# A change to a kernel

A Trainium2 kernel in raw Bass. Each change is traced through the code before it is run; then its result is given, and at the end why.

## The inputs

From the reference program:

~~~python
kernel_name = 'mk_adaln_ffn_d1_seqx_r8_f71a4a'
_drawn_inputs = setup_inputs
def setup_inputs(seed: int=0):
    np.random.seed(seed)
    _w = jnp.asarray
    def _rec_inputs():
        import jax
        import jax.numpy as jnp
        _rk = jax.random.key(seed)
        x = -8.015e-05 + 0.9999 * jax.random.normal(jax.random.fold_in(_rk, 1), (128, 32, 256), jnp.float32)
        _lenS = 32 - jax.random.randint(jax.random.fold_in(_rk, 7), (128,), 0, max(1, 32 // 4) + 1, jnp.int32)
        _lenS2 = 32 - jax.random.randint(jax.random.fold_in(_rk, 8), (128,), 0, max(1, 32 // 4) + 1, jnp.int32)
        cond_1024 = 0.00191187 + 0.999416 * jax.random.normal(jax.random.fold_in(_rk, 11), (128, 128), jnp.float32)
        return (x, cond_1024)
    x, cond_1024 = _rec_inputs()
    def _L0_cond_setup():
        import jax, jax.numpy as jnp
        import numpy as np
        B, N, V_DIM, Q_DIM = (32, 100, 256, 128)
        key = jax.random.key(seed)
        k1, k2, k3, k4 = jax.random.split(key, 4)
        v = jax.random.normal(k1, (B, N, V_DIM), dtype=jnp.float32)
        q = jax.random.normal(k2, (B, Q_DIM), dtype=jnp.float32)
        W3 = jax.random.normal(k3, (Q_DIM, V_DIM), dtype=jnp.float32) * (1.0 / np.sqrt(Q_DIM))
        b3 = jnp.zeros((V_DIM,), dtype=jnp.float32)
        W2 = jax.random.normal(k4, (V_DIM, V_DIM), dtype=jnp.float32) * (1.0 / np.sqrt(V_DIM))
        b2 = jnp.zeros((V_DIM,), dtype=jnp.float32)
        return {'v': v, 'q': q, 'W3': W3, 'b3': b3, 'W2': W2, 'b2': b2}
    _L0_cond_all = _L0_cond_setup()
    _L0_cond_in = {k: v for k, v in _L0_cond_all.items() if k in ('W3', 'b3', 'W2', 'b2')}
    del _L0_cond_all
    def _L0_ffn_setup():
        import jax, jax.numpy as jnp
        import numpy as np
        D_MODEL = 256
        HIDDEN = int(2 * D_MODEL * 4 / 3)
        def ternary_quant(w):
            s = jnp.mean(jnp.abs(w))
            q = jnp.clip(jnp.round(w / s), -1.0, 1.0) * s
            return w + jax.lax.stop_gradient(q - w)
        key = jax.random.key(seed)
        k0, k1, k2, k3 = jax.random.split(key, 4)
        x = jax.random.normal(k0, (4, 512, D_MODEL), dtype=jnp.float32)
        std_in = 1.0 / np.sqrt(D_MODEL)
        std_h = 1.0 / np.sqrt(HIDDEN)
        w1 = jax.random.uniform(k1, (HIDDEN, D_MODEL), jnp.float32, -std_in, std_in)
        w3 = jax.random.uniform(k2, (HIDDEN, D_MODEL), jnp.float32, -std_in, std_in)
        w2 = jax.random.uniform(k3, (D_MODEL, HIDDEN), jnp.float32, -std_h, std_h)
        return {'x': x, 'w1': w1, 'w3': w3, 'w2': w2}
    _L0_ffn_all = _L0_ffn_setup()
    _L0_ffn_in = {k: v for k, v in _L0_ffn_all.items() if k in ('w1', 'w3', 'w2')}
    del _L0_ffn_all
    return {'x': x, 'cond_1024': cond_1024, 'L0_cond_W3': _L0_cond_in['W3'], 'L0_cond_b3': _L0_cond_in['b3'], 'L0_cond_W2': _L0_cond_in['W2'], 'L0_cond_b2': _L0_cond_in['b2'], 'L0_ffn_w1': _L0_ffn_in['w1'], 'L0_ffn_w3': _L0_ffn_in['w3'], 'L0_ffn_w2': _L0_ffn_in['w2']}
def setup_inputs(seed=0):
    import zlib
    import numpy as np
    out = dict(_drawn_inputs(seed))
    spreads = {'L0_cond_b3': (0.0, 0.1), 'L0_cond_b2': (0.0, 0.8)}
    factors = {}
    for name, (base, spread) in spreads.items():
        noise = np.random.default_rng([zlib.crc32(name.encode()), seed]).standard_normal(out[name].shape)
        drawn = base * np.exp(spread * noise) if base else spread * noise
        out[name] = jnp.asarray(drawn.astype(out[name].dtype))
    for name, factor in factors.items():
        out[name] = (out[name] * factor).astype(out[name].dtype)
    return out
~~~

## The kernel

This version passes the check below.

~~~python
from contextlib import ExitStack
import concourse.bass as bass
from concourse import mybir
F32 = mybir.dt.float32
F32R = mybir.dt.float32r
BF16 = mybir.dt.bfloat16
ALU = mybir.AluOpType
ACT = mybir.ActivationFunctionType
AX = mybir.AxisListType
P = 128
WARM_UP = 5
BANK = 512
def adaln_ternary_ffn_kernel(nc, x, cond, W3, b3, W2, b2, w1, w3, w2, out):
    B, S, D = x.shape
    Q = cond.shape[1]
    H = w1.shape[0]
    DC = D // P
    HC = H // P
    HR = H - HC * P
    HR2 = 64
    RM = HR2 + HR
    W2_HALF = (HC + 1) // 2
    STEPS = HC + 1
    PARTS = [range(0, 2), range(2, STEPS)]
    LOADED = STEPS // 2
    GT = BANK
    NG = B * S // GT
    TT = GT // P
    HALVES = 2
    NH = NG * HALVES
    HT = GT // HALVES
    HB = HT // S
    HTT = TT // HALVES
    AHEAD = 2
    EARLY = AHEAD * HALVES
    SUMMED = (1, 2)
    NCT = 4
    SUM_AT = range(STEPS + 2, (NG - 1) * STEPS, STEPS)
    FIRST_OUT = 5
    TURNED = range(NG - 1)
    NC = 4
    BT = 32
    QB = P // BT
    QF = HALVES * HB
    HTB = HT // BT
    W_COUNT = float(H * D)
    assert B == P and Q == P and HR <= HR2 and RM <= P and NG == 8 and HT % S == 0 and DC == 2 and STEPS == 6 and EARLY == 4 and S == BT and len(SUM_AT) == NG - AHEAD
    x_v = x.rearrange("b s d -> (b s) d").rearrange("(g t p) d -> g p t d", t=TT, p=P)
    x_b = x.rearrange("b s d -> (b s) d").rearrange("(n b t) (c q e) -> n q t c b e", b=HTB, t=BT, c=DC, e=BT)
    out_b = out.rearrange("b s d -> (b s) d").rearrange("(g b t) (c q e) -> g q t c b e", b=GT // BT, t=BT, c=DC, e=BT)
    out_v = out.rearrange("b s d -> (b s) d").rearrange("(g t p) d -> g p t d", t=TT, p=P)
    with ExitStack() as ctx:
        def sb(name, shape, dt):
            return ctx.enter_context(nc.sbuf_tensor(name, shape, dt))
        def sem(name):
            return ctx.enter_context(nc.semaphore(name))
        cond_sb = sb("cond_sb", [P, Q], F32)
        b_rows = sb("b_rows", [2 * DC, P], F32)
        condT = sb("condT", [P, B], F32)
        b_cols = sb("b_cols", [P, 2 * DC], F32)
        b3_col = [b_cols[:, c:c + 1] for c in range(DC)]
        b2_col = [b_cols[:, DC + c:DC + c + 1] for c in range(DC)]
        W3_sb = sb("W3_sb", [P, D], F32)
        W2_sb = sb("W2_sb", [P, DC, D], F32)
        qT = sb("qT", [P, NH, DC, HB], F32)
        w1_sb = sb("w1_sb", [P, STEPS, D], F32)
        w3_sb = sb("w3_sb", [P, STEPS, D], F32)
        w2_sb = sb("w2_sb", [P, DC, H], F32)
        w1_t = sb("w1_t", [P, STEPS, D], BF16)
        w3_t = sb("w3_t", [P, STEPS, D], BF16)
        w2_t = sb("w2_t", [P, DC, H], BF16)
        abs_sums = sb("abs_sums", [P, 3, 2], F32)
        scales = sb("scales", [P, 3], F32)
        limits = sb("limits", [P, 3], F32)
        inverse = sb("inverse", [P, 3], F32)
        checked = sb("checked", [P, 3], F32)
        out_scale = sb("out_scale", [P, 1], F32)
        T13 = sb("T13", [P, DC, 2 * HC * P + 2 * HR2], F32R)
        T2 = sb("T2", [P, STEPS, D], F32R)
        ident = sb("ident", [P, P], F32)
        ident16 = sb("ident16", [P, P], BF16)
        ones = sb("ones", [P, P], F32)
        mix = sb("mix", [P, P], F32)
        warm = sb("warm", [P, 1], F32)
        xo = sb("xo", [P, AHEAD + 1, TT, D], F32)
        sizes = [sb(f"size{k}", [P, n], F32) for k, n in enumerate((STEPS * D, STEPS * D, DC * H))]
        xb = sb("xb", [P, NH, DC, HT], F32)
        turned = sb("turned", [P, 2, DC, GT], F32)
        xT = sb("xT", [P, 2, DC, HT], F32)
        vsum = sb("vsum", [P, 2, DC * HB], F32)
        y = sb("y", [P, 2, DC, HT], F32)
        x1 = sb("x1", [P, 2, DC, HT], F32)
        ct = sb("ct", [P, NCT, DC, HT], F32)
        c_hi = sb("c_hi", [P, NC, DC, GT], F32R)
        c_lo = sb("c_lo", [P, NC, DC, GT], F32R)
        silu = sb("silu", [P, 2, GT], F32)
        gf = sb("gf", [P, 3, GT], F32)
        g_hi = [sb(f"g_hi{j}", [P, GT], F32R) for j in range(HC)]
        g_lo = [sb(f"g_lo{j}", [P, GT], F32R) for j in range(HC)]
        g_rest = sb("g_rest", [P, GT], F32R)
        bank = ctx.enter_context(nc.psum_tensor("bank", [P, 8, BANK], F32))
        h1 = [bank[:, 2 * s, :] for s in range(2)]
        h3 = [bank[:, 2 * s + 1, :] for s in range(2)]
        o = [bank[:, 4 + b, :].rearrange("p (t d) -> p t d", t=2) for b in range(TT // 2)]
        o_turned = [bank[:, 4 + c, :] for c in range(DC)]
        o_last = bank[:, 6, 0:D]
        condT_ps = bank[:, 4, 0:B]
        b_cols_ps = bank[:, 3, 0:2 * DC]
        q_first_ps = bank[:, 5, 0:DC * QF].rearrange("p (c b) -> p c b", c=DC)
        q_rest_ps = bank[:, 4, 0:DC * (B - QF)].rearrange("p (c b) -> p c b", c=DC)
        sums_ps = [bank[:, b, 0:2] for b in (4, 5, 7)]
        w13_ps = [[bank[:, 2 + k + 2 * part, :].bitcast(BF16)[:, 0:DC * len(PARTS[part]) * P]
                   .rearrange("p (c n) -> p c n", c=DC) for part in range(2)] for k in range(2)]
        w2_ps = [bank[:, 4 + b, :].bitcast(BF16) for b in range(2)]
        def mixed_of(n):
            return bank[:, (6, 0, 2, 0)[n], :]
        def z_of(n):
            b = (7, 1, 7, 6)[n] if n < EARLY else (7, 6)[n % 2]
            return bank[:, b, :].rearrange("p (c n) -> p c n", c=DC)
        got_cond, got_W3, got_b = sem("got_cond"), sem("got_W3"), sem("got_b")
        got_W2 = [sem(f"got_W2_{k}") for k in range(DC)]
        got_w1, got_w3 = [[sem(f"got_w{k}_{part}") for part in range(2)] for k in (1, 3)]
        got_w2 = sem("got_w2")
        got_first = [sem(f"got_first{t}") for t in range(HTT)]
        got_half = [sem(f"got_half{n}") for n in range(1, EARLY)]
        got_blocks = [sem(f"got_blocks{n}") for n in range(NH)]
        got_group = sem("got_group")
        stored = sem("stored")
        turned_stored = [sem(f"turned_stored{s}") for s in range(2)]
        added = sem("added")
        const_ready = sem("const_ready")
        zeroed = sem("zeroed")
        mix_ready = sem("mix_ready")
        first_part_done = sem("first_part_done")
        condT_done, condT_copied = sem("condT_done"), sem("condT_copied")
        b_cols_done, b_cols_copied = sem("b_cols_done"), sem("b_cols_copied")
        q_done, q_ready, q_rest_ready = sem("q_done"), sem("q_ready"), sem("q_rest_ready")
        abs_done, sums_done, limit_done = sem("abs_done"), sem("sums_done"), sem("limit_done")
        scale_step = sem("scale_step")
        first_abs_done = sem("first_abs_done")
        ternary_done = [sem(f"ternary_done{k}") for k in range(3)]
        checked_done = sem("checked_done")
        first_hi_done, early_hi_done, early_lo_done = sem("first_hi_done"), sem("early_hi_done"), sem("early_lo_done")
        wT_done = sem("wT_done")
        part_done = [sem("w1_part_done"), sem("w3_part_done")]
        T1_copied, T3_copied, T2_copied = sem("T1_copied"), sem("T3_copied"), sem("T2_copied")
        mixed_done, xT_done, vsum_done, y_done, x1_done = sem("mixed_done"), sem("xT_done"), sem("vsum_done"), sem("y_done"), sem("x1_done")
        z_done, relu_done, c_hi_done, c_lo_done = sem("z_done"), sem("relu_done"), sem("c_hi_done"), sem("c_lo_done")
        h1_done, h3_done = sem("h1_done"), sem("h3_done")
        silu_done, g_done, g_hi_done, g_lo_done = sem("silu_done"), sem("g_done"), sem("g_hi_done"), sem("g_lo_done")
        o_done = [sem(f"o_done{b}") for b in range(2)]
        o_free = [sem(f"o_free{b}") for b in range(2)]
        block = ctx.enter_context(nc.Block())
        def by_batch(ap):
            return ap.rearrange("p (b s) -> p b s", s=S)
        def flat(ap):
            return ap.rearrange("p c n -> p (c n)")
        def over_sequence(ap):
            return ap.unsqueeze(2).broadcast_to([P, DC * HB, S])
        def half_of(tensor, n):
            return tensor[:, n // HALVES % NC, :, n % HALVES * HT:(n % HALVES + 1) * HT]
        def kept(g):
            return xo[:, min(g, AHEAD)]
        def rows_of(j):
            return slice(0, P) if j < HC else slice(0, HR)
        def summed_at(m):
            return (SUM_AT.index(m) + AHEAD) * HALVES if m in SUM_AT else None
        @block.sync
        def _(sp):
            for free in o_free:
                sp.sem_inc(free, 1)
            def load_half(n):
                g, h = n // HALVES, n % HALVES
                sp.dma_start(kept(g)[:, h * HTT:(h + 1) * HTT], x_v[g, :, h * HTT:(h + 1) * HTT]).then_inc(got_half[n - 1], 16)
            def load_w13(w_sb, w, got, between=None):
                cut = LOADED * P
                sp.dma_start(w_sb[:, 0:LOADED, :], w[0:cut, :].rearrange("(j p) d -> p j d", p=P)).then_inc(got[0], 16)
                if between is not None:
                    load_half(between)
                sp.dma_start(w_sb[:, LOADED:HC, :], w[cut:HC * P, :].rearrange("(j p) d -> p j d", p=P)).then_inc(got[1], 16)
                sp.dma_start(w_sb[0:HR, HC, :], w[HC * P:H, :]).then_inc(got[1], 16)
            sp.dma_start(kept(0)[:, 0], x_v[0, :, 0]).then_inc(got_first[0], 16)
            sp.dma_start(W3_sb[:], W3).then_inc(got_W3, 16)
            sp.dma_start(kept(0)[:, 1], x_v[0, :, 1]).then_inc(got_first[1], 16)
            load_half(1)
            for k in range(DC):
                sp.dma_start(W2_sb[:, k], W2[k * P:(k + 1) * P, :]).then_inc(got_W2[k], 16)
            load_half(2)
            sp.wait_ge(zeroed, 2)
            load_w13(w1_sb, w1, got_w1, between=3)
            load_w13(w3_sb, w3, got_w3)
            sp.dma_start(w2_sb[:], w2.rearrange("(c p) h -> p c h", p=P)).then_inc(got_w2, 16)
            def load_blocks(n):
                for q in range(QB):
                    sp.dma_start(xb[q * BT:(q + 1) * BT, n].rearrange("t c (b e) -> t c b e", e=BT), x_b[n, q]
                                 ).then_inc(got_blocks[n], 16)
            for n in [*range(EARLY, EARLY + 3 * HALVES), *range(EARLY), *range(EARLY + 3 * HALVES, NH)]:
                load_blocks(n)
            sp.dma_start(kept(NG - 1), x_v[NG - 1]).then_inc(got_group, 16)
            for g in TURNED:
                sp.wait_ge(added, DC * (g + 1))
                for q in range(QB):
                    sp.dma_start(out_b[g, q], turned[q * BT:(q + 1) * BT, g % 2].rearrange("t c (b e) -> t c b e", e=BT)
                                 ).then_inc(turned_stored[g % 2], 16)
            for b, t0, t1, n in ((0, 0, 2, 1), (1, 2, 3, 1), (1, 3, 4, 2)):
                sp.wait_ge(o_free[b], NG + n)
                sp.dma_start(out_v[NG - 1, :, t0:t1], kept(NG - 1)[:, t0:t1]).then_inc(stored, 16)
            sp.wait_ge(stored, 16 * (TT // 2 + 1))
            for s in range(2):
                sp.wait_ge(turned_stored[s], 16 * QB * len(TURNED[s::2]))
        @block.gpsimd
        def _(pool):
            nc.gpsimd.memset(ident[:], 0.0).then_inc(const_ready, 1)
            pool.wait_ge(const_ready, 1)
            nc.gpsimd.affine_select(out=ident[:], in_=ident[:], compare_op=ALU.not_equal, fill=1.0, base=0,
                                    pattern=[[-1, P]], channel_multiplier=1).then_inc(const_ready, 1)
            nc.gpsimd.memset(w1_sb[:, HC, :], 0.0).then_inc(zeroed, 1)
            nc.gpsimd.memset(w3_sb[:, HC, :], 0.0).then_inc(zeroed, 1)
            pool.wait_ge(const_ready, 2)
            nc.gpsimd.tensor_copy(ident16[:], ident[:]).then_inc(const_ready, 1)
            nc.gpsimd.memset(ones[:], 1.0).then_inc(const_ready, 1)
            nc.gpsimd.memset(T2[:, HC, :].bitcast(F32), 0.0).then_inc(zeroed, 1)
            nc.gpsimd.memset(g_rest[:].bitcast(F32), 0.0).then_inc(zeroed, 1)
            def scale_by_q(n):
                pool.wait_ge(y_done, n - EARLY + 1 + len(SUMMED))
                pool.wait_ge(z_done, n - 1)
                nc.gpsimd.tensor_tensor(by_batch(flat(x1[:, n % 2])), by_batch(flat(y[:, n % 2])),
                                        over_sequence(flat(qT[:, n])), ALU.mult).then_inc(x1_done, 1)
            def lo_of_c(n):
                pool.wait_ge(c_hi_done, n - EARLY + 1)
                nc.gpsimd.tensor_tensor(half_of(c_lo, n), ct[:, n % NCT], half_of(c_hi, n).bitcast(F32),
                                        ALU.subtract).then_inc(c_lo_done, 1)
            for n in range(HALVES):
                pool.wait_ge(relu_done, DC * (n + 1))
                nc.gpsimd.tensor_copy(half_of(c_hi, n), ct[:, n % NCT]).then_inc(first_hi_done, 1)
            pool.wait_ge(early_lo_done, 1)
            pool.wait_ge(x1_done, EARLY)
            for n in range(1, EARLY):
                if n < HALVES:
                    pool.wait_ge(first_hi_done, n + 1)
                else:
                    pool.wait_ge(early_hi_done, n - HALVES + 1)
                nc.gpsimd.tensor_tensor(half_of(c_lo, n), ct[:, n % NCT], half_of(c_hi, n).bitcast(F32),
                                        ALU.subtract).then_inc(early_lo_done, 1)
            def add_x(g):
                for c in range(DC):
                    pool.wait_ge(o_free[c], g + 2)
                    for h in range(HALVES):
                        pool.wait_ge(got_blocks[g * HALVES + h], 16 * QB)
                    there = turned[:, g % 2, c].rearrange("p (h n) -> p h n", h=HALVES)
                    nc.gpsimd.tensor_tensor(there, there, xb[:, g * HALVES:(g + 1) * HALVES, c], ALU.add).then_inc(added, 1)
            for n in range(EARLY, NH, HALVES):
                for i in range(HALVES):
                    scale_by_q(n + i)
                if n // HALVES > AHEAD:
                    add_x(n // HALVES - AHEAD)
                for i in range(HALVES):
                    lo_of_c(n + i)
            add_x(TURNED[-1])
        @block.scalar
        def _(act):
            act.dma_start(cond_sb[:], cond).then_inc(got_cond, 16)
            act.dma_start(b_rows[0:DC, :], b3.rearrange("(c p) -> c p", p=P)).then_inc(got_b, 16)
            act.dma_start(b_rows[DC:2 * DC, :], b2.rearrange("(c p) -> c p", p=P)).then_inc(got_b, 16)
            act.wait_ge(const_ready, 2)
            nc.scalar.activation(warm[:], ident[:, 0:1], ACT.Silu)
            act.wait_ge(condT_done, 1)
            nc.scalar.copy(condT[:], condT_ps).then_inc(condT_copied, 1)
            act.wait_ge(b_cols_copied, 1)
            act.wait_ge(q_done, 2 * DC)
            for c in range(DC):
                nc.scalar.activation(qT[:, HALVES:NH, c, :], q_rest_ps[:, c].rearrange("p (h b) -> p h b", b=HB), ACT.Relu,
                                     bias=b3_col[c]).then_inc(q_rest_ready, 1)
            def relu(n):
                act.wait_ge(z_done, n + 1)
                if n >= NCT + EARLY:
                    act.wait_ge(c_lo_done, n - NCT - EARLY + 1)
                elif n >= NCT:
                    act.wait_ge(early_lo_done, n - NCT + 1)
                for c in range(DC):
                    nc.scalar.activation(ct[:, n % NCT, c, :], z_of(n)[:, c, :], ACT.Relu, bias=b2_col[c]
                                         ).then_inc(relu_done, 1)
            def hi_of_c(n):
                act.wait_ge(relu_done, DC * (n + 1))
                nc.scalar.copy(half_of(c_hi, n), ct[:, n % NCT]).then_inc(c_hi_done, 1)
            def abs_sum(k, w_sb, part, got, count):
                act.wait_ge(got, count)
                flat_w = w_sb[:].rearrange("p a b -> p (a b)")
                half = LOADED * D if k < 2 else H
                cols = slice(part * half, (part + 1) * half)
                nc.scalar.activation(sizes[k][:, cols], flat_w[:, cols], ACT.Abs,
                                     accum_out=abs_sums[:, k, part:part + 1]).then_inc(abs_done, 1)
            def signs_of_T13(k, part, copied):
                act.wait_ge(part_done[k], part + 1)
                first, whole = PARTS[part][0], len(PARTS[part]) - part
                nc.scalar.activation(T13[:, :, (k * HC + first) * P:(k * HC + first + whole) * P],
                                     w13_ps[k][part][:, :, 0:whole * P], ACT.Sign).then_inc(copied, 1)
                if part:
                    rest = 2 * HC * P + k * HR2
                    nc.scalar.activation(T13[:, :, rest:rest + HR2], w13_ps[k][part][:, :, whole * P:whole * P + HR2],
                                         ACT.Sign).then_inc(copied, 1)
            def signs_of_T2():
                act.wait_ge(wT_done, 1)
                act.wait_ge(zeroed, 4)
                nc.scalar.activation(T2[:, 0:W2_HALF, :],
                                     w2_ps[0][:, 0:W2_HALF * D].rearrange("p (j d) -> p j d", d=D), ACT.Sign
                                     ).then_inc(T2_copied, 1)
            def signs_of_T2_end():
                nc.scalar.activation(T2[:, W2_HALF:HC, :],
                                     w2_ps[1][:, 0:(HC - W2_HALF) * D].rearrange("p (j d) -> p j d", d=D), ACT.Sign
                                     ).then_inc(T2_copied, 1)
                for row in (0, HR2):
                    nc.scalar.activation(T2[row:row + HR, HC, :],
                                         w2_ps[1][0:HR, (HC - W2_HALF) * D:(STEPS - W2_HALF) * D], ACT.Sign
                                         ).then_inc(T2_copied, 1)
            relu(0)
            abs_sum(0, w1_sb, 0, got_w1[0], 16)
            abs_sum(0, w1_sb, 1, got_w1[1], 32)
            relu(1)
            abs_sum(1, w3_sb, 0, got_w3[0], 16)
            abs_sum(1, w3_sb, 1, got_w3[1], 32)
            signs_of_T13(0, 0, T1_copied)
            relu(2)
            signs_of_T13(1, 0, T3_copied)
            abs_sum(2, w2_sb, 1, got_w2, 16)
            def silu_step(m):
                j = m % STEPS
                r = rows_of(j)
                act.wait_ge(h1_done, m + 1)
                if m >= 2:
                    act.wait_ge(g_done, m - 1)
                nc.scalar.activation(silu[r, m % 2, :], h1[j % 2][r], ACT.Silu, scale=checked[r, 0:1]
                                     ).then_inc(silu_done, 1)
            def hi_step(m):
                j = m % STEPS
                act.wait_ge(g_done, m + 1)
                hi = g_hi[j][:] if j < HC else g_rest[0:HR, :]
                nc.scalar.copy(hi, gf[rows_of(j), m % 3, :]).then_inc(g_hi_done, 1)
            act.wait_ge(checked_done, 1)
            silu_step(0)
            relu(3)
            signs_of_T13(0, 1, T1_copied)
            signs_of_T13(1, 1, T3_copied)
            for m in range(NG * STEPS):
                n = summed_at(m)
                if n is not None:
                    hi_step(m)
                    for i in range(HALVES):
                        relu(n + i)
                        hi_of_c(n + i)
                if m + 1 < NG * STEPS:
                    silu_step(m + 1)
                if n is None:
                    hi_step(m)
                if m == 1:
                    signs_of_T2()
                if m == 2:
                    signs_of_T2_end()
        @block.tensor
        def _(pe):
            def mix_x(n):
                if n:
                    pe.wait_ge(got_half[n - 1], 16)
                if n == 3:
                    pe.wait_ge(x1_done, 2)
                if n == 2:
                    pe.wait_ge(b_cols_done, 1)
                mixed = mixed_of(n)
                for t in range(HTT):
                    if n == 0 and t == 1:
                        transpose_b()
                        project_q(q_first_ps, slice(0, QF))
                    if n == 0:
                        pe.wait_ge(got_first[t], 16)
                    for c in range(DC):
                        there = mixed[:, c * HT + t * P:c * HT + (t + 1) * P]
                        rows = kept(n // HALVES)[:, n % HALVES * HTT + t, c * P:(c + 1) * P]
                        if n in SUMMED:
                            last = pe.transpose(there, rows, ident[:])
                        else:
                            last = pe.matmul(there, rows, mix[:], start=True, stop=True)
                last.then_inc(mixed_done, 1)
            def project_q(q_ps, sequences):
                pe.wait_ge(got_W3, 16)
                pe.wait_ge(condT_copied, 1)
                for c in range(DC):
                    pe.matmul(q_ps[:, c], W3_sb[:, c * P:(c + 1) * P], condT[:, sequences], start=True, stop=True
                              ).then_inc(q_done, 1)
            def transpose_b():
                pe.wait_ge(got_b, 16 * 2)
                pe.transpose(b_cols_ps, b_rows[:], ident[0:2 * DC, 0:2 * DC]).then_inc(b_cols_done, 1)
            def project_by_parts(n):
                z = z_of(n)
                for k in range(DC):
                    if n == 0:
                        pe.wait_ge(got_W2[k], 16)
                    if k:
                        pe.wait_ge(x1_done, n + 1)
                    else:
                        pe.wait_ge(first_part_done, n + 1)
                    for c in range(DC):
                        last = pe.matmul(z[:, c, :], W2_sb[:, k, c * P:(c + 1) * P], x1[:, n % 2, k, :],
                                         start=(k == 0 and c == 0), stop=(k == DC - 1), skip_group_check=True)
                last.then_inc(z_done, 1)
            def project_c(n):
                pe.wait_ge(x1_done, n + 1)
                if n >= EARLY:
                    pe.wait_ge(relu_done, DC * (n - n % HALVES))
                elif n == 2:
                    pe.wait_ge(relu_done, DC)
                z = z_of(n)
                for c in range(DC):
                    if c and n == 2:
                        pe.wait_ge(const_ready, 4)
                        pe.wait_ge(q_rest_ready, DC)
                        sum_partitions(0)
                    if c and n == 3:
                        pe.wait_ge(x1_done, EARLY - 1)
                        transpose_w13(0, 0, w1_t)
                        pe.wait_ge(q_ready, DC)
                        sum_partitions(1)
                    for k in range(DC):
                        last = pe.matmul(z[:, c, :], W2_sb[:, k, c * P:(c + 1) * P], x1[:, n % 2, k, :],
                                         start=(k == 0), stop=(k == DC - 1))
                last.then_inc(z_done, 1)
            def sum_partitions(k):
                if k == 2:
                    pe.wait_ge(first_abs_done, 1)
                pe.wait_ge(abs_done, (2, 4, 5)[k])
                pe.matmul(sums_ps[k], ones[:], abs_sums[:, k, :], start=True, stop=True).then_inc(sums_done, 1)
            def transpose_w13(k, part, w_t):
                pe.wait_ge(ternary_done[k], part + 1)
                for c in range(DC):
                    for i, j in enumerate(PARTS[part]):
                        last = pe.transpose(w13_ps[k][part][:, c, i * P:(i + 1) * P], w_t[:, j, c * P:(c + 1) * P],
                                            ident16[:])
                last.then_inc(part_done[k], 1)
            def transpose_w2():
                pe.wait_ge(ternary_done[2], 1)
                pe.wait_ge(T3_copied, 3)
                for j in range(STEPS):
                    rows = P if j < HC else HR
                    for c in range(DC):
                        col = (j % W2_HALF) * D + c * P
                        last = pe.transpose(w2_ps[j // W2_HALF][0:rows, col:col + P], w2_t[:, c, j * P:j * P + rows],
                                            ident16[:])
                last.then_inc(wT_done, 1)
            filler = nc.const_aps.tensor(1.0, [P, BANK], BF16)
            for _ in range(WARM_UP):
                pe.matmul(bank[:, 7, :], filler[:, 0:P], filler, start=True, stop=True)
            pe.wait_ge(const_ready, 2)
            pe.wait_ge(got_cond, 16)
            pe.transpose(condT_ps, cond_sb[:], ident[:]).then_inc(condT_done, 1)
            def keep_busy(n):
                for _ in range(n):
                    pe.matmul(bank[:, 7, 0:P], filler[:, 0:P], filler[:, 0:P], start=True, stop=True)
            keep_busy(2)
            pe.wait_ge(mix_ready, 6)
            mix_x(0)
            project_q(q_rest_ps, slice(QF, B))
            mix_x(1)
            project_by_parts(0)
            mix_x(2)
            project_by_parts(1)
            mix_x(3)
            project_c(2)
            project_c(3)
            def hidden_product(m, dst, col, done):
                g, j = m // STEPS, m % STEPS
                w = P if j < HC else RM
                passes = [(k, part) for k in range(DC) for part in (c_hi, c_lo)]
                for i, (k, part) in enumerate(passes):
                    last = pe.matmul(dst[j % 2][0:w, :], T13[:, k, col:col + w], part[:, g % NC, k, :],
                                     start=(i == 0), stop=(i == len(passes) - 1))
                last.then_inc(done, 1)
            def h1_step(m):
                j = m % STEPS
                g = m // STEPS
                if j == 0 and g < AHEAD:
                    pe.wait_ge(early_lo_done, HALVES * (g + 1))
                elif j == 0:
                    pe.wait_ge(c_lo_done, HALVES * (g - AHEAD + 1))
                if m >= 2:
                    pe.wait_ge(g_done, m - 1)
                hidden_product(m, h1, (j if j < HC else 2 * HC) * P, h1_done)
            def h3_step(m):
                hidden_product(m, h3, (HC + m % STEPS) * P, h3_done)
            def output_share(m, b, tiles):
                g, j = m // STEPS, m % STEPS
                pe.wait_ge(g_lo_done, m + 1)
                parts = [(g_hi[j], P), (g_lo[j], P)] if j < HC else [(g_rest, RM)]
                if j == 0:
                    pe.wait_ge(o_free[b], g + 1)
                for i, (part, rows) in enumerate(parts):
                    for n, (t, out_ps) in enumerate(tiles.items()):
                        last = pe.matmul(out_ps, part[0:rows, t * P:(t + 1) * P], T2[0:rows, j, :],
                                         start=(j == 0 and i == 0 and n == 0), stop=(j == HC),
                                         skip_group_check=True)
                if j == HC:
                    last.then_inc(o_done[b], 1)
            def turned_step(m):
                g, j = m // STEPS, m % STEPS
                pe.wait_ge(g_lo_done, m + 1)
                parts = [(g_hi[j], P), (g_lo[j], P)] if j < HC else [(g_rest, RM)]
                if m == 0:
                    pe.wait_ge(T2_copied, 4)
                for c in range(DC):
                    if j == 0:
                        pe.wait_ge(o_free[c], g + 1)
                    for i, (part, rows) in enumerate(parts):
                        last = pe.matmul(o_turned[c], T2[0:rows, j, c * P:(c + 1) * P], part[0:rows, :],
                                         start=(j == 0 and i == 0), stop=(j == HC))
                    if j == HC:
                        last.then_inc(o_done[c], 1)
            def output_step(m):
                if m // STEPS in TURNED:
                    turned_step(m)
                    return
                for b in range(TT // 2):
                    output_share(m, b, {2 * b + t: o[b][:, t, :] for t in range(2)})
            pe.wait_ge(x1_done, EARLY)
            pe.wait_ge(T1_copied, 1)
            h1_step(0)
            transpose_w13(1, 0, w3_t)
            h1_step(1)
            pe.wait_ge(relu_done, DC * HALVES)
            pe.wait_ge(T3_copied, 1)
            h3_step(0)
            transpose_w13(0, 1, w1_t)
            h3_step(1)
            transpose_w13(1, 1, w3_t)
            pe.wait_ge(relu_done, DC * (EARLY - 1))
            sum_partitions(2)
            LAST = (NG - 1) * STEPS
            for m in range(NG * STEPS):
                j = m % STEPS
                if m >= 2:
                    if m == 2:
                        pe.wait_ge(T1_copied, 3)
                    h1_step(m)
                    if m == 2:
                        pe.wait_ge(T3_copied, 3)
                    if j < HC:
                        h3_step(m)
                if m == 2:
                    transpose_w2()
                n = summed_at(m)
                if n is not None:
                    project_c(n)
                    project_c(n + 1)
                ready = m - 2
                if FIRST_OUT <= m < LAST + 2 and (ready % STEPS != 0 or n is not None):
                    if m == FIRST_OUT:
                        for late in range(ready):
                            output_step(late)
                    elif ready % STEPS == 1 and summed_at(m - 1) is None:
                        output_step(ready - 1)
                    output_step(ready)
            pe.wait_ge(relu_done, DC * NH)
            last_tiles = [(0, {0: o[0][:, 0, :], 1: o[0][:, 1, :]}), (1, {2: o[1][:, 0, :]}), (1, {3: o_last})]
            for j in range(STEPS - 3):
                for b, tiles in last_tiles:
                    output_share(LAST + j, b, tiles)
            for b, tiles in last_tiles:
                for j in range(STEPS - 3, STEPS):
                    output_share(LAST + j, b, tiles)
        @block.vector
        def _(dve):
            def scale_mixed(n):
                dve.wait_ge(q_rest_ready, DC)
                if n in SUMMED:
                    dve.wait_ge(y_done, nth_summed(n))
                else:
                    dve.wait_ge(mixed_done, n + 1)
                if n >= 2:
                    dve.wait_ge(z_done, n - 1)
                whole = flat(y[:, n % 2]) if n in SUMMED else mixed_of(n)
                nc.vector.tensor_tensor(by_batch(flat(x1[:, n % 2])), by_batch(whole),
                                        over_sequence(flat(qT[:, n])), ALU.mult).then_inc(x1_done, 1)
            def scale_by_parts(n):
                if n in SUMMED:
                    dve.wait_ge(y_done, nth_summed(n))
                else:
                    dve.wait_ge(mixed_done, n + 1)
                for k, done in enumerate((first_part_done, x1_done)):
                    whole = y[:, n % 2, k] if n in SUMMED else mixed_of(n)[:, k * HT:(k + 1) * HT]
                    nc.vector.tensor_tensor(by_batch(x1[:, n % 2, k]), by_batch(whole),
                                            qT[:, n, k].unsqueeze(2).broadcast_to([P, HB, S]), ALU.mult).then_inc(done, 1)
            def transpose_x(n):
                dve.wait_ge(got_blocks[n], 16 * QB)
                if n >= EARLY + 2:
                    dve.wait_ge(y_done, nth_summed(n - 2))
                nc.vector.transpose(flat(xT[:, n % 2]), flat(xb[:, n])).then_inc(xT_done, 1)
            def transposed(n):
                return mixed_of(n) if n in SUMMED else flat(xT[:, n % 2])
            def nth_summed(n):
                return SUMMED.index(n) + 1 if n in SUMMED else n - EARLY + 1 + len(SUMMED)
            def sum_sequence(n):
                if n in SUMMED:
                    dve.wait_ge(mixed_done, n + 1)
                else:
                    dve.wait_ge(xT_done, n - EARLY + 1)
                nc.vector.tensor_reduce(vsum[:, n % 2, :], by_batch(transposed(n)), AX.X, ALU.add).then_inc(vsum_done, 1)
            def add_sum(n):
                dve.wait_ge(vsum_done, nth_summed(n))
                if n >= EARLY:
                    dve.wait_ge(x1_done, max(n - 1, SUMMED[-1] + 1))
                nc.vector.scalar_tensor_tensor(
                    out=by_batch(flat(y[:, n % 2])), in0=by_batch(transposed(n)), scalar=float(S),
                    in1=over_sequence(vsum[:, n % 2, :]), op0=ALU.mult, op1=ALU.add).then_inc(y_done, 1)
            def early_lo(n):
                dve.wait_ge(first_hi_done, n + 1)
                nc.vector.tensor_tensor(half_of(c_lo, n), ct[:, n % NCT], half_of(c_hi, n).bitcast(F32),
                                        ALU.subtract).then_inc(early_lo_done, 1)
            def early_hi(n):
                dve.wait_ge(relu_done, DC * (n + 1))
                nc.vector.tensor_copy(half_of(c_hi, n), ct[:, n % NCT]).then_inc(early_hi_done, 1)
            def flat_weight(w):
                return w[:].rearrange("p a b -> p (a b)")
            def abs_sum(k, w_sb, n, got):
                dve.wait_ge(got, 16)
                nc.vector.scalar_tensor_tensor(out=sizes[k][:, 0:n], in0=flat_weight(w_sb)[:, 0:n], scalar=-1.0,
                                               in1=flat_weight(w_sb)[:, 0:n], op0=ALU.mult, op1=ALU.max,
                                               accum_out=abs_sums[:, k, 0:1]).then_inc(first_abs_done, 1)
            def limit(k):
                dve.wait_ge(sums_done, k + 1)
                nc.vector.tensor_scalar(limits[:, k:k + 1], sums_ps[k][:, 0:1], sums_ps[k][:, 1:2], 0.5 / W_COUNT,
                                        ALU.add, ALU.mult).then_inc(limit_done, 1)
            def above_limit(k, w_sb, w_t, cols):
                dve.wait_ge(limit_done, k + 1)
                nc.vector.scalar_tensor_tensor(out=flat_weight(w_t)[:, cols], in0=sizes[k][:, cols],
                                               scalar=limits[:, k:k + 1], in1=flat_weight(w_sb)[:, cols],
                                               op0=ALU.is_gt, op1=ALU.mult).then_inc(ternary_done[k], 1)
            def check_scales(cols, step):
                nc.vector.tensor_scalar(scales[:, cols], limits[:, cols], 2.0, None, ALU.mult).then_inc(scale_step, 1)
                dve.wait_ge(scale_step, step + 1)
                nc.vector.reciprocal(inverse[:, cols], scales[:, cols]).then_inc(scale_step, 1)
                dve.wait_ge(scale_step, step + 2)
                nc.vector.scalar_tensor_tensor(out=checked[:, cols], in0=inverse[:, cols], scalar=0.0,
                                               in1=scales[:, cols], op0=ALU.mult, op1=ALU.add
                                               ).then_inc(checked_done, 1)
            nc.vector.memset(mix[:], 0.0).then_inc(mix_ready, 1)
            dve.wait_ge(mix_ready, 1)
            for i in range(P // S):
                nc.vector.memset(mix[i * S:(i + 1) * S, i * S:(i + 1) * S], 1.0).then_inc(mix_ready, 1)
            dve.wait_ge(const_ready, 2)
            dve.wait_ge(mix_ready, 5)
            nc.vector.scalar_tensor_tensor(out=mix[:], in0=ident[:], scalar=float(S), in1=mix[:], op0=ALU.mult,
                                           op1=ALU.add).then_inc(mix_ready, 1)
            dve.wait_ge(b_cols_done, 1)
            nc.vector.tensor_copy(b_cols[:], b_cols_ps).then_inc(b_cols_copied, 1)
            dve.wait_ge(b_cols_copied, 1)
            dve.wait_ge(q_done, DC)
            for c in range(DC):
                nc.vector.tensor_scalar(qT[:, 0:HALVES, c, :], q_first_ps[:, c].rearrange("p (h b) -> p h b", b=HB), b3_col[c],
                                        0.0, ALU.add, ALU.max).then_inc(q_ready, 1)
            dve.wait_ge(q_ready, DC)
            parts = [slice(part[0] * D, (part[-1] + 1) * D) for part in PARTS]
            scale_by_parts(0)
            for n in SUMMED:
                sum_sequence(n)
                add_sum(n)
                if n < HALVES:
                    scale_by_parts(n)
                else:
                    scale_mixed(n)
            early_lo(0)
            scale_mixed(3)
            limit(0)
            above_limit(0, w1_sb, w1_t, parts[0])
            limit(1)
            above_limit(1, w3_sb, w3_t, parts[0])
            check_scales(slice(0, 1), 0)
            above_limit(0, w1_sb, w1_t, parts[1])
            above_limit(1, w3_sb, w3_t, parts[1])
            abs_sum(2, w2_sb, H, got_w2)
            early_hi(2)
            def g_step(m):
                g, j = m // STEPS, m % STEPS
                r = rows_of(j)
                dve.wait_ge(silu_done, m + 1)
                if m >= 3:
                    dve.wait_ge(g_lo_done, m - 2)
                if j < HC:
                    dve.wait_ge(h3_done, g * HC + j + 1)
                second = h3[j % 2] if j < HC else h1[j % 2][HR2:RM, :]
                if g == 0:
                    nc.vector.tensor_tensor(gf[r, m % 3, :], silu[r, m % 2, :], second, ALU.mult).then_inc(g_done, 1)
                else:
                    nc.vector.scalar_tensor_tensor(out=gf[r, m % 3, :], in0=second, scalar=out_scale[r], in1=silu[r, m % 2, :],
                                                   op0=ALU.mult, op1=ALU.mult).then_inc(g_done, 1)
            def lo_step(m):
                j = m % STEPS
                dve.wait_ge(g_hi_done, m + 1)
                hi = g_hi[j][:] if j < HC else g_rest[0:HR, :]
                lo = g_lo[j][:] if j < HC else g_rest[HR2:RM, :]
                nc.vector.tensor_tensor(lo, gf[rows_of(j), m % 3, :], hi.bitcast(F32), ALU.subtract
                                        ).then_inc(g_lo_done, 1)
            def residual(g, b, out_ps, t0, t1, done):
                dve.wait_ge(o_done[b], done)
                dve.wait_ge(got_group, 16)
                xg = kept(g)[:, t0:t1, :]
                nc.vector.tensor_tensor(xg, out_ps, xg, ALU.add).then_inc(o_free[b], 1)
            def scale_and_add_x(c):
                dve.wait_ge(o_free[c], 2)
                for n in range(HALVES):
                    dve.wait_ge(got_blocks[n], 16 * QB)
                there = turned[:, 0, c].rearrange("p (h n) -> p h n", h=HALVES)
                nc.vector.scalar_tensor_tensor(out=there, in0=there, scalar=out_scale[:, 0:1], in1=xb[:, 0:HALVES, c],
                                               op0=ALU.mult, op1=ALU.add).then_inc(added, 1)
            def turn(g, c):
                dve.wait_ge(o_done[c], g + 1)
                if g - 2 in TURNED:
                    dve.wait_ge(turned_stored[g % 2], 16 * QB * (g // 2))
                nc.vector.transpose(turned[:, g % 2, c], o_turned[c]).then_inc(o_free[c], 1)
            def due_in(steps, m):
                n = summed_at(m + steps)
                return n if n is not None and n > EARLY else EARLY if summed_at(m + steps - 1) == EARLY else None
            for m in range(NG * STEPS + 1):
                g, j = m // STEPS, m % STEPS
                if 0 < g < NG and j == 2:
                    for c in range(DC):
                        turn(g - 1, c)
                if m < NG * STEPS:
                    g_step(m)
                if m:
                    lo_step(m - 1)
                if m == 1:
                    early_hi(3)
                if m == 0:
                    limit(2)
                    above_limit(2, w2_sb, w2_t, slice(0, DC * H))
                if m == 5:
                    check_scales(slice(1, 3), 2)
                    dve.wait_ge(checked_done, 2)
                    nc.vector.tensor_tensor(out_scale[:], checked[:, 1:2], checked[:, 2:3], ALU.mult
                                            ).then_inc(scale_step, 1)
                    dve.wait_ge(scale_step, 5)
                if summed_at(m + 6) is not None:
                    transpose_x(summed_at(m + 6))
                n = due_in(6, m)
                if n is not None:
                    sum_sequence(n)
                n = due_in(5, m)
                if n is not None:
                    add_sum(n)
                n = due_in(4, m)
                if n is not None:
                    transpose_x(n + 1)
                n = due_in(3, m)
                if n is not None:
                    sum_sequence(n + 1)
                n = due_in(2, m)
                if n is not None:
                    add_sum(n + 1)
                if m == STEPS + 2:
                    for c in range(DC):
                        scale_and_add_x(c)
            residual(NG - 1, 0, o[0], 0, 2, NG)
            residual(NG - 1, 1, o[1][:, 0:1, :], 2, 3, NG)
            residual(NG - 1, 1, o_last.unsqueeze(1), 3, 4, NG + 1)
_INS = ["x", "cond_1024", "L0_cond_W3", "L0_cond_b3", "L0_cond_W2", "L0_cond_b2", "L0_ffn_w1", "L0_ffn_w3", "L0_ffn_w2"]
_OUTS = [((128, 32, 256), "float32")]
def kernel(**inputs):
    import numpy as _np
    import concourse.bacc as _bacc
    from concourse import mybir as _mybir
    from concourse.bass_utils import run_bass_kernel_spmd as _run
    nc = _bacc.Bacc("TRN2", target_bir_lowering=False, num_devices=1)
    arrays, args = {}, []
    for name in _INS:
        a = _np.ascontiguousarray(inputs[name])
        arrays[f"in_{name}_dram"] = a
        args.append(nc.dram_tensor(f"in_{name}_dram", a.shape, _mybir.dt.from_np(a.dtype), kind="ExternalInput").ap())
    for i, (shape, dtype) in enumerate(_OUTS):
        dt = _mybir.dt.from_np(_np.dtype(dtype))
        args.append(nc.dram_tensor(f"out_{i}_dram", shape, dt, kind="ExternalOutput").ap())
    adaln_ternary_ffn_kernel(nc, *args)
    r = _run(nc, [arrays], core_ids=[0])
    return r.results[0]["out_0_dram"]
~~~

## The check

Each version is built for the chip and then run in the instruction-level simulator with its race detector on. The run must end, and the outputs must be finite and agree with the reference within bounds. A version can fail by a data race, a semaphore race, a deadlock, NaN or inf, wrong values, a read of memory that it has not written, or a refusal by the build. The simulator fills memory that was never written with NaN and refuses most reads of bytes that still belong to an earlier tile.

## Change 1, to the kernel above

~~~diff
--- before.py
+++ after.py
@@ -106,8 +106,7 @@
         o_last = bank[:, 6, 0:D]
         condT_ps = bank[:, 4, 0:B]
         b_cols_ps = bank[:, 3, 0:2 * DC]
-        q_first_ps = bank[:, 5, 0:DC * QF].rearrange("p (c b) -> p c b", c=DC)
-        q_rest_ps = bank[:, 4, 0:DC * (B - QF)].rearrange("p (c b) -> p c b", c=DC)
+        qT_ps = bank[:, 5, 0:DC * B].rearrange("p (c b) -> p c b", c=DC)
         sums_ps = [bank[:, b, 0:2] for b in (4, 5, 7)]
         w13_ps = [[bank[:, 2 + k + 2 * part, :].bitcast(BF16)[:, 0:DC * len(PARTS[part]) * P]
                    .rearrange("p (c n) -> p c n", c=DC) for part in range(2)] for k in range(2)]
@@ -117,8 +116,7 @@
         def z_of(n):
             b = (7, 1, 7, 6)[n] if n < EARLY else (7, 6)[n % 2]
             return bank[:, b, :].rearrange("p (c n) -> p c n", c=DC)
-        got_cond, got_W3, got_b = sem("got_cond"), sem("got_W3"), sem("got_b")
-        got_W2 = [sem(f"got_W2_{k}") for k in range(DC)]
+        got_cond, got_W3, got_W2, got_b = sem("got_cond"), sem("got_W3"), sem("got_W2"), sem("got_b")
         got_w1, got_w3 = [[sem(f"got_w{k}_{part}") for part in range(2)] for k in (1, 3)]
         got_w2 = sem("got_w2")
         got_first = [sem(f"got_first{t}") for t in range(HTT)]
@@ -183,8 +181,7 @@
             sp.dma_start(W3_sb[:], W3).then_inc(got_W3, 16)
             sp.dma_start(kept(0)[:, 1], x_v[0, :, 1]).then_inc(got_first[1], 16)
             load_half(1)
-            for k in range(DC):
-                sp.dma_start(W2_sb[:, k], W2[k * P:(k + 1) * P, :]).then_inc(got_W2[k], 16)
+            sp.dma_start(W2_sb[:], W2.rearrange("(c p) n -> p c n", p=P)).then_inc(got_W2, 16)
             load_half(2)
             sp.wait_ge(zeroed, 2)
             load_w13(w1_sb, w1, got_w1, between=3)
@@ -267,9 +264,10 @@
             act.wait_ge(condT_done, 1)
             nc.scalar.copy(condT[:], condT_ps).then_inc(condT_copied, 1)
             act.wait_ge(b_cols_copied, 1)
-            act.wait_ge(q_done, 2 * DC)
+            act.wait_ge(q_ready, DC)
+            act.wait_ge(q_done, DC)
             for c in range(DC):
-                nc.scalar.activation(qT[:, HALVES:NH, c, :], q_rest_ps[:, c].rearrange("p (h b) -> p h b", b=HB), ACT.Relu,
+                nc.scalar.activation(qT[:, HALVES:NH, c, :], qT_ps[:, c, QF:B].rearrange("p (h b) -> p h b", b=HB), ACT.Relu,
                                      bias=b3_col[c]).then_inc(q_rest_ready, 1)
             def relu(n):
                 act.wait_ge(z_done, n + 1)
@@ -369,7 +367,7 @@
                 for t in range(HTT):
                     if n == 0 and t == 1:
                         transpose_b()
-                        project_q(q_first_ps, slice(0, QF))
+                        project_q()
                     if n == 0:
                         pe.wait_ge(got_first[t], 16)
                     for c in range(DC):
@@ -380,11 +378,11 @@
                         else:
                             last = pe.matmul(there, rows, mix[:], start=True, stop=True)
                 last.then_inc(mixed_done, 1)
-            def project_q(q_ps, sequences):
+            def project_q():
                 pe.wait_ge(got_W3, 16)
                 pe.wait_ge(condT_copied, 1)
                 for c in range(DC):
-                    pe.matmul(q_ps[:, c], W3_sb[:, c * P:(c + 1) * P], condT[:, sequences], start=True, stop=True
+                    pe.matmul(qT_ps[:, c, :], W3_sb[:, c * P:(c + 1) * P], condT[:], start=True, stop=True
                               ).then_inc(q_done, 1)
             def transpose_b():
                 pe.wait_ge(got_b, 16 * 2)
@@ -392,8 +390,6 @@
             def project_by_parts(n):
                 z = z_of(n)
                 for k in range(DC):
-                    if n == 0:
-                        pe.wait_ge(got_W2[k], 16)
                     if k:
                         pe.wait_ge(x1_done, n + 1)
                     else:
@@ -412,12 +408,12 @@
                 for c in range(DC):
                     if c and n == 2:
                         pe.wait_ge(const_ready, 4)
-                        pe.wait_ge(q_rest_ready, DC)
                         sum_partitions(0)
                     if c and n == 3:
                         pe.wait_ge(x1_done, EARLY - 1)
                         transpose_w13(0, 0, w1_t)
                         pe.wait_ge(q_ready, DC)
+                        pe.wait_ge(q_rest_ready, DC)
                         sum_partitions(1)
                     for k in range(DC):
                         last = pe.matmul(z[:, c, :], W2_sb[:, k, c * P:(c + 1) * P], x1[:, n % 2, k, :],
@@ -457,8 +453,9 @@
             keep_busy(2)
             pe.wait_ge(mix_ready, 6)
             mix_x(0)
-            project_q(q_rest_ps, slice(QF, B))
+            keep_busy(3)
             mix_x(1)
+            pe.wait_ge(got_W2, 16)
             project_by_parts(0)
             mix_x(2)
             project_by_parts(1)
@@ -652,7 +649,7 @@
             dve.wait_ge(b_cols_copied, 1)
             dve.wait_ge(q_done, DC)
             for c in range(DC):
-                nc.vector.tensor_scalar(qT[:, 0:HALVES, c, :], q_first_ps[:, c].rearrange("p (h b) -> p h b", b=HB), b3_col[c],
+                nc.vector.tensor_scalar(qT[:, 0:HALVES, c, :], qT_ps[:, c, 0:QF].rearrange("p (h b) -> p h b", b=HB), b3_col[c],
                                         0.0, ALU.add, ALU.max).then_inc(q_ready, 1)
             dve.wait_ge(q_ready, DC)
             parts = [slice(part[0] * D, (part[-1] + 1) * D) for part in PARTS]
~~~

### Trace

1. The hunks, in order.
 - PSUM views: `q_first_ps` (bank 5, 32 columns) and `q_rest_ps` (bank 4, 224 columns) go; `qT_ps` takes bank 5, columns 0:256.
 - Semaphores: the list `got_W2` becomes one semaphore.
 - Sync queue: two W2 loads become one, into `W2_sb[:]`.
 - Scalar: `q_done >= 4` becomes `q_ready >= 2` and `q_done >= 2`; the source is now `qT_ps[:, c, QF:B]`.
 - Tensor, `mix_x`: the call becomes `project_q()`.
 - Tensor, `project_q`: full `condT[:]`, into `qT_ps[:, c, :]`.
 - Tensor, `project_by_parts`: the `got_W2[k]` waits go.
 - Tensor, `project_c`: `q_rest_ready` moves from before `sum_partitions(0)` (bank 4) to before `sum_partitions(1)` (bank 5).
 - Tensor, main sequence: the second projection is replaced by `keep_busy(3)` (bank 7); `got_W2 >= 16` precedes `project_by_parts(0)`.
 - Vector: the first part is read from `qT_ps[:, c, 0:QF]`.

2. Shapes. B = 128, DC = 2, S = 32, GT = 512, HT = 256, so HB = 8, QF = 16, NG = 8 and NH = 16. `qT_ps` holds 2*128 = 256 fp32, 1024 bytes, within the 2 KiB bank. For c = 1 the output is columns 128:256. The product is `W3_sb[:, 128:256]` transposed times `condT[:]`, [128,128], matching `qT_ps[:, 1, :]`. Vector takes sequences 0:16 as (2, 8) for `qT[:, 0:2, c, :]`. Scalar takes 16:128, 112 columns as (14, 8), for `qT[:, 2:16, c, :]`. Together they cover all 128 sequences once, with the same b3 bias and a clamp at zero on both engines. Values are unchanged.

3. Does the second `start=True` in bank 5 damage the first product? The Trainium skill on PSUM states that such a matmul clears the written-bits over the whole bank in the quadrants written, not the data. Each product here is a single matmul with `start=True, stop=True`, and none adds later, so columns 0:128 keep their numbers. Closed.

4. Can two engines meet in bank 5? The same page makes the bank and quadrant the unit of collision, reads against reads included. The accesses are:
 - Tensor writes twice, each `.then_inc(q_done, 1)`, to a total of 2.
 - Vector runs `dve.wait_ge(q_done, DC)`, that is 2, so both writes are complete; it then reads twice, each incrementing `q_ready`, to 2.
 - Scalar runs `act.wait_ge(q_ready, DC)`, so both Vector reads are complete, then reads twice, bringing `q_rest_ready` to 2.
 - Tensor next writes bank 5 in `sum_partitions(1)`, after `pe.wait_ge(q_ready, DC)` and `pe.wait_ge(q_rest_ready, DC)`.
 The tensor writes between are mixed(0) in bank 6, the filler in 7, mixed(1) in 0, z(0) in 7, mixed(2) in 2, z(1) in 1, mixed(3) in 0, z(2) in 7, sums(0) in 4, z(3) in 6 and the first w1 transposes in 2. None is bank 5. The chain is write, Vector read, Scalar read, write, with a semaphore at every link.

5. Bank 4 after the moved wait. `sum_partitions(0)` writes columns 0:2 of bank 4. The earlier contents are only `condT_ps`, whose reader is the Scalar copy that increments `condT_copied`. Tensor waited `condT_copied >= 1` in `project_q`, long before. No q data lives in bank 4 now, so the removed `q_rest_ready` wait there guarded nothing that remains. The matmul's inputs are also covered: `ones` by `const_ready >= 4`, `abs_sums` by `abs_done >= 2`.
 Vector's `limit(0)` reads bank 4 after `sums_done >= 1`. The next tensor write of bank 4 is `transpose_w13(0, 1, w1_t)`, which waits `ternary_done[0] >= 2`; Vector raises that to 2 after `limit_done` has been waited on. Closed.

6. Does anything else lean on the old wait at n = 2? The readers of `qT[:, n]` for n >= 2 are Vector's `scale_mixed`, which opens with `dve.wait_ge(q_rest_ready, DC)`, and Pool's `scale_by_q`. For n = 4, Pool waits `y_done >= 3`; the third increment is Vector's `add_sum(4)`, issued after Vector passed the `q_rest_ready` wait in `scale_mixed(2)`. For n = 15 the count is 14, later still. That wait lay with Vector all along, not with the moved tensor line. Closed.

7. The combined W2 load. `"(c p) n -> p c n"` puts row c*128 + p at `W2_sb[p, c, :]`, the bytes the two slices wrote. It is a plain fp32 copy with contiguous 256-element rows, and partitions lie in dim 0 of the SBUF side. One DMA adds 16 to `got_W2`. The skill's DMA page says that only the full 16 means all data landed; `pe.wait_ge(got_W2, 16)` asks for exactly that, with no other DMA on the semaphore. All readers (`project_by_parts(0)`, `(1)` and `project_c`) come later on the tensor queue. No `got_W2[k]` index survives in the printed code.

8. Filler writes. `keep_busy(3)` writes `bank[:, 7, 0:P]`. Is bank 7 being read then? Its first reader is Scalar's `relu(0)`, after `z_done >= 1`, which comes from `project_by_parts(0)`, later on the same queue. That projection opens with `start=True` at k = 0, c = 0, which clears the whole bank's bits. Then c = 1 with start off overwrites its clear columns, and k = 1 adds to both halves. Filler values in columns 0:128 cannot leak into z(0). Both writes are from the tensor engine, whose matmuls start and complete in program order by the skill.

9. Deadlock test. Scalar now waits for Vector's `q_ready`. Vector needs `mix_ready`, `const_ready >= 2`, `b_cols_done` and `q_done >= 2`. The last two come from tensor inside `mix_x(0)`, at t = 1. Tensor there needs `got_first[0]`, `got_b`, `got_W3` and `condT_copied`; the last is a Scalar copy issued before Scalar's new wait. The two `b_rows` loads are also issued earlier. `mix_ready >= 6` is met by Vector before it waits for `b_cols_done`. No cycle exists.
 Further on, `scale_mixed(2)` needs `q_rest_ready`, which Scalar supplies before `relu(0)`. Tensor's wait at n = 3 is then met already: Tensor passes `x1_done >= 3` before it, and the third increment is `scale_mixed(2)` itself.

10. Semaphore totals. `q_done` ends at 2, and no wait asks for 4: the waits are Scalar `DC` and Vector `DC`. `q_ready` ends at 2 with one incrementing engine and three waiters, all at 2. `q_rest_ready` ends at 2. All three are monotonic and have a single producer engine. Scalar's repeated `q_done >= 2` is redundant but harmless.

11. Operand legality and bias reads. `qT_ps[:, c, QF:B]` is a PSUM source on Scalar with an fp32 SBUF output; `qT_ps[:, c, 0:QF]` is Vector's only PSUM tensor input. `b3_col` is guarded by `b_cols_copied` on both engines. Columns start at multiples of 4 bytes, and each matmul stays inside one bank.

12. Weighing. The riskiest new access is Scalar's read of bank 5, shared with Vector's read and later overwritten by `sum_partitions(1)`. `act.wait_ge(q_ready, DC)` closes the front and `pe.wait_ge(q_rest_ready, DC)` closes the back. Data coverage, the W2 completion count and the filler all close. The forecast is that the version passes.

Verdict before the run: it passes the check (chance of passing: 96 in 100).

### Result

The version passed the check. It also gave the right result on a Trainium2 chip.

## Why change 1 passed

A near version failed with a data race:

~~~text
PsumBankConflict: PSUM bank conflict (core 0): Activation READ(bank) and the earlier DVE READ(bank) both use PSUM bank 5, partitions 0-31, and nothing orders them: the earlier instruction is DVE instruction #9 and engine Activation is only synchronized with DVE instructions through #7.
[cut]
~~~

From that version to this one:

~~~diff
--- before.py
+++ after.py
@@ -265,4 +265,5 @@
             nc.scalar.copy(condT[:], condT_ps).then_inc(condT_copied, 1)
             act.wait_ge(b_cols_copied, 1)
+            act.wait_ge(q_ready, DC)
             act.wait_ge(q_done, DC)
             for c in range(DC):
~~~

Widening `qT_ps` puts both q projections in bank 5. Vector reads columns `0:QF` and Scalar reads columns `QF:B`. The columns are disjoint, but the Trainium skill's PSUM page makes bank and quadrant the unit of collision, reads against reads included.

`act.wait_ge(q_ready, DC)` closes this. Each of Vector's two `tensor_scalar` reads increments `q_ready`, so Scalar's `activation` reads start only after both are complete. At the other end, `pe.wait_ge(q_rest_ready, DC)` keeps `sum_partitions(1)` from overwriting bank 5 while Scalar reads it.

The near version lacks only the `q_ready` wait. Its Scalar waits left are `b_cols_copied` and `q_done`; the second comes from Tensor and orders Scalar after the matmuls, not after Vector's reads. The message says so: Activation is synchronized with DVE only through #7 and meets #9. Counting Vector's compute instructions from 1 gives five memsets, the `mix` operation, the `b_cols` copy as #7, and the two bank 5 reads as #8 and #9. The message does not name the lines, so this mapping is likely, but it fits exactly. The added wait cannot form a cycle: the `condT_copied` that Tensor and Vector depend on comes from a Scalar copy issued before it.

The trace in hindsight. The forecast was right. Step 4 decided it: it treated two reads of one bank as a conflict and found the `q_ready` link between Vector and Scalar. Step 9 rightly tested the same wait for deadlock. Recounted and sound are 14 × 8 = 112 columns, `y_done >= 3` for n = 4 and 14 for n = 15, and `q_done` ending at 2. The simulator pass settles the ordering and deadlock doubts for the checker; the chip run separately gave the right result.

To carry over. When two results are merged into one PSUM bank with readers on two engines, check for a semaphore from the first reader's last read to the second reader, even for disjoint columns; a wait on the producing matmuls does not order the readers.
